# A change to a kernel

A Trainium2 kernel in Tile. Each change is traced through the code before it is run; then its result is given, and at the end why.

## The inputs

The reference program's inputs, by name, type and shape:

~~~text
x: float32 [128, 32, 512]
itok_B_78_3631: int32 [128]
L0_cond_log_dt: float32 [32]
L0_cond_C: float32 [32, 64, 2]
L0_cond_log_A_real: float32 [32, 64]
L0_cond_A_imag: float32 [32, 64]
L0_cond_D: float32 [32]
L0_ffn_gate_w: float32 [16, 512]
L0_ffn_bias: float32 [16]
L0_ffn_Wg: float32 [16, 256, 512]
L0_ffn_Wu: float32 [16, 256, 512]
L0_ffn_Wd: float32 [16, 512, 256]
L0_ffn_Sg: float32 [256, 512]
L0_ffn_Su: float32 [256, 512]
L0_ffn_Sd: float32 [512, 256]
~~~

## The kernel

This version passes the check below.

~~~python
import math
from contextlib import ExitStack
import numpy as np
import concourse.bass as bass
import concourse.tile as tile
from concourse import mybir
from concourse.masks import make_identity
from concourse._compat import with_exitstack
F32 = mybir.dt.float32
BF16 = mybir.dt.bfloat16
F16 = mybir.dt.float16
I32 = mybir.dt.int32
AF = mybir.ActivationFunctionType
ALU = mybir.AluOpType
AX = mybir.AxisListType
PSUM = bass.MemoryType.PSUM
SYNC = mybir.DependencyInfo(mybir.DependencyClass.Sync, mybir.DependencyReason.DATA)
P = 128
B, H, L, N = 128, 32, 512, 64
E, TOPK, I = 16, 4, 256
KT = L // P
IT = I // P
HB = 4
NB = H // HB
TB = HB * P
NC2 = H * N // P
PAD = P
YW = L + E
R = 3
SPARE = 16
AHEAD = 4
NT = (B * H * TOPK - E) // P + E
WSZ = 2 * KT * I + IT * L
TWO_PI = 2.0 * math.pi
C1 = 6.28125
C2 = math.floor((TWO_PI - C1) * 2.0**20) / 2.0**20
C3 = TWO_PI - C1 - C2
LN2_1 = 45426.0 / 65536.0
LN2_2 = math.log(2.0) - LN2_1
SERIES = [1.0 / math.factorial(n) for n in range(7, 0, -1)]
LA, LB = 32, 16
ROUND = 1.5 * 2.0**23
@with_exitstack
def ssm_moe_kernel(
    ctx: ExitStack,
    tc: tile.TileContext,
    x: bass.AP,
    length: bass.AP,
    log_dt: bass.AP,
    c_ri: bass.AP,
    log_a: bass.AP,
    a_imag: bass.AP,
    d_skip: bass.AP,
    gate_w: bass.AP,
    bias: bass.AP,
    w_all: bass.AP,
    out: bass.AP,
):
    nc = tc.nc
    WD = 2 * KT * I
    const = ctx.enter_context(tc.tile_pool(name="const", bufs=1))
    big = ctx.enter_context(tc.tile_pool(name="big", bufs=1))
    xp = ctx.enter_context(tc.tile_pool(name="xp", bufs=2))
    fp = ctx.enter_context(tc.tile_pool(name="fp", bufs=2))
    sp = ctx.enter_context(tc.tile_pool(name="sp", bufs=2))
    d1 = ctx.enter_context(tc.tile_pool(name="d1", bufs=1, space=bass.MemoryType.DRAM))
    ps_m = ctx.enter_context(tc.tile_pool(name="ps_m", bufs=2, space=PSUM))
    ps_g = ctx.enter_context(tc.tile_pool(name="ps_g", bufs=2, space=PSUM))
    ps_u = ctx.enter_context(tc.tile_pool(name="ps_u", bufs=2, space=PSUM))
    ps_o = ctx.enter_context(tc.tile_pool(name="ps_o", bufs=2, space=PSUM))
    conv = ctx.enter_context(ExitStack())
    ks1 = conv.enter_context(tc.tile_pool(name="ks1", bufs=1))
    yp = conv.enter_context(tc.tile_pool(name="yp", bufs=2))
    def small(name, shape, src, dtype=F32):
        t = const.tile(shape, dtype, tag=name, name=name)
        nc.sync.dma_start(out=t, in_=src)
        return t
    logs = const.tile([P, 2, NC2], F32, tag="logs", name="logs")
    for j in range(2):
        nc.sync.dma_start(
            out=logs[j * N : (j + 1) * N, 0, :], in_=log_dt[j].partition_broadcast(N)
        )
    nc.sync.dma_start(out=logs[:, 1, :], in_=log_a)
    aim = small("aim", [P, NC2], a_imag)
    cc = small("cc", [P, 2, NC2], c_ri)
    dsk = const.tile([LA, H, LB], F32, tag="dsk", name="dsk")
    nc.gpsimd.memset(dsk, 0.0)
    nc.sync.dma_start(out=dsk[LA - 1 : LA, :, LB - 1], in_=d_skip)
    len_row_i = small("len_row_i", [P, B], length.partition_broadcast(P), I32)
    len_col_i = small("len_col_i", [P, 1], length.unsqueeze(1), I32)
    bias_b = small("bias_b", [P, E], bias.partition_broadcast(P))
    gw = small("gw", [P, KT, E], gate_w)
    yT = big.tile([P, KT, H * P], F32, tag="yT", name="yT")
    ring = big.tile([P, R, WSZ], F32, tag="ring", name="ring")
    ring_flat = ring.rearrange("p r w -> p (r w)")
    w_sh = ring[:, R - 1, :]
    y_rows = d1.tile([B * H, YW], F32, tag="y_rows", name="y_rows")
    out_bh = out[: B * H, :].rearrange("(b h) l -> b h l", h=H)
    def load_x(tb, name):
        t = xp.tile([P, HB, L], F32, tag="x", name=f"{name}{tb}")
        nc.sync.dma_start(out=t, in_=x[:, tb * HB : (tb + 1) * HB, :])
        return t
    ident = const.tile([P, P], F32, tag="ident", name="ident")
    make_identity(nc, ident)
    def iota(name, pattern, base, mult=0, shape=None):
        t = const.tile(shape or [P, pattern[0][1]], F32, tag=name, name=name)
        nc.gpsimd.iota(
            t,
            pattern,
            base=base,
            channel_multiplier=mult,
            allow_small_or_imprecise_dtypes=True,
        )
        return t
    lpos = iota("lpos", [[-1, L]], L - 1)
    cpos = iota("cpos", [[1, P]], 0)
    tpos = iota("tpos", [[1, NT]], 0)
    epos = iota("epos", [[1, E]], 0)
    ppos = iota("ppos", [[0, 1]], 0, 1)
    lab = const.tile([P, LA + LB], F32, tag="lab", name="lab")
    for part, n, step in ((lab[:, :LA], LA, LB), (lab[:, LA:], LB, 1)):
        nc.gpsimd.iota(
            part,
            [[-step, n]],
            base=step * (n - 1),
            channel_multiplier=0,
            allow_small_or_imprecise_dtypes=True,
        )
    half_pi = const.tile([P, 1], F32, tag="half_pi", name="half_pi")
    nc.gpsimd.memset(half_pi, math.pi / 2)
    ones = const.tile([P, P], BF16, tag="ones", name="ones")
    nc.gpsimd.memset(ones, 1.0)
    before = const.tile([P, E, E], BF16, tag="before", name="before")
    nc.gpsimd.memset(before, 1.0)
    nc.gpsimd.affine_select(
        out=before,
        in_=before,
        compare_op=ALU.is_gt,
        fill=0.0,
        base=0,
        pattern=[[1, E], [-1, E]],
        channel_multiplier=0,
    )
    upto = const.tile([E, E], BF16, tag="upto", name="upto")
    nc.gpsimd.memset(upto, 1.0)
    nc.gpsimd.affine_select(
        out=upto,
        in_=upto,
        compare_op=ALU.is_ge,
        fill=0.0,
        base=0,
        pattern=[[1, E]],
        channel_multiplier=-1,
    )
    less = const.tile([E, P], BF16, tag="less", name="less")
    nc.gpsimd.memset(less, -float(KT - 1))
    run_on = const.tile([P, E, H], F32, tag="run_on", name="run_on")
    nc.gpsimd.memset(run_on, 1.0)
    nc.gpsimd.memset(run_on[:, :, 0:1], 0.0)
    len_col = const.tile([P, 1], F32, tag="len_col", name="len_col")
    nc.vector.tensor_copy(len_col, len_col_i)
    key_row = const.tile([P, B], F32, tag="key_row", name="key_row")
    nc.vector.tensor_copy(key_row, len_row_i)
    key_col = const.tile([P, 1], F32, tag="key_col", name="key_col")
    for key, raw, own in ((key_row, key_row, cpos), (key_col, len_col, ppos)):
        nc.vector.tensor_scalar(key, raw, 0.0, float(L), ALU.max, ALU.min)
        nc.vector.scalar_tensor_tensor(key, key, float(P), own, ALU.mult, ALU.subtract)
    longer = const.tile([P, B], BF16, tag="longer", name="longer")
    nc.vector.tensor_scalar(longer, key_row, key_col, None, ALU.is_lt)
    reach = const.tile([P, KT], BF16, tag="reach", name="reach")
    nc.vector.memset(reach, 1.0)
    for n in range(1, KT):
        nc.vector.tensor_scalar(
            reach[:, n : n + 1], len_col, float(n * P), None, ALU.is_gt
        )
    def ptile(name):
        return const.tile([P, NC2], F32, tag=name, name=name)
    def reduce_angle(r, k):
        nc.vector.tensor_scalar(k, r, 1.0 / TWO_PI, ROUND, ALU.mult, ALU.add)
        nc.vector.tensor_scalar(k, k, ROUND, None, ALU.subtract)
        for part in (C1, C2, C3):
            nc.vector.scalar_tensor_tensor(r, k, -part, r, ALU.mult, ALU.add)
        nc.vector.tensor_scalar(r, r, -math.pi, math.pi, ALU.max, ALU.min)
    def exp_parts(v, q, k, s):
        nc.vector.tensor_scalar(v, v, -87.0, 88.0, ALU.max, ALU.min)
        nc.vector.tensor_scalar(k, v, 1.0 / math.log(2.0), ROUND, ALU.mult, ALU.add)
        nc.vector.tensor_scalar(k, k, ROUND, None, ALU.subtract)
        for part in (LN2_1, LN2_2):
            nc.vector.scalar_tensor_tensor(v, k, -part, v, ALU.mult, ALU.add)
        nc.vector.tensor_scalar(q, v, SERIES[0], None, ALU.mult)
        for c in SERIES[1:]:
            nc.vector.scalar_tensor_tensor(q, q, c, v, ALU.add, ALU.mult)
        nc.vector.tensor_scalar(s, k, 127.0, 2.0**23, ALU.add, ALU.mult)
    def exp_into(dst, v, name):
        shape = list(v.shape)
        k, q = (ks1.tile(shape, F32, tag=f"exp_{t}", name=f"{name}_{t}") for t in "kq")
        s = ks1.tile(shape, I32, tag="exp_s", name=f"{name}_s")
        exp_parts(v, q, k, s)
        nc.vector.scalar_tensor_tensor(dst, q, 1.0, s.bitcast(F32), ALU.add, ALU.mult)
    NX = LA + LB
    CHUNKS = ((0, 2), (2, 4), (6, 4), (10, 6))
    NMAX = max(n for _, n in CHUNKS)
    WMAX = NMAX * NX
    def wide(name, w, dtype=F32, most=WMAX):
        return ks1.tile([P, most], dtype, tag=name, name=f"{name}{w}")[:, :w]
    dn = const.tile([P, 2, NC2], F32, tag="dn", name="dn")
    exp_into(dn.rearrange("p a c -> p (a c)"), logs.rearrange("p a c -> p (a c)"), "dn")
    dt, nar = dn[:, 0, :], dn[:, 1, :]
    dta_r, dta_i = ptile("dta_r"), ptile("dta_i")
    nc.vector.scalar_tensor_tensor(dta_r, nar, -1.0, dt, ALU.mult, ALU.mult)
    nc.vector.tensor_mul(dta_i, aim, dt)
    f_r = ks1.tile([P, NC2, 2, LB], F32, tag="f_r", name="f_r")
    f_i = ks1.tile([P, NC2, 2, LB], F32, tag="f_i", name="f_i")
    nc.gpsimd.memset(f_r, 0.0)
    nc.gpsimd.memset(f_i, 0.0)
    zero = const.tile([2 * NMAX, PAD], F32, tag="zero", name="zero")
    nc.gpsimd.memset(zero, 0.0)
    def waves(c0, n, lead):
        w = lead + n * NX
        v, r, k, q = (wide(t, w) for t in ("wv", "wr", "wk", "wq"))
        s, mag = wide("ws", w, I32), wide("wm", w)
        def pairs(t):
            return t[:, lead:].rearrange("p (c x) -> p c x", x=NX)
        by_l = lab.unsqueeze(1).to_broadcast([P, n, NX])
        nc.vector.tensor_mul(
            pairs(r), by_l, dta_i[:, c0 : c0 + n].unsqueeze(2).to_broadcast([P, n, NX])
        )
        nc.gpsimd.tensor_mul(
            pairs(v), by_l, dta_r[:, c0 : c0 + n].unsqueeze(2).to_broadcast([P, n, NX])
        )
        if lead:
            nc.vector.tensor_copy(r[:, :lead], dta_i)
            nc.vector.tensor_copy(v[:, :lead], dta_r)
        reduce_angle(r, k)
        nc.vector.scalar_tensor_tensor(k, r, -1.0, r, ALU.mult, ALU.max)
        nc.scalar.activation(k, k, AF.Sin, bias=half_pi, scale=-1.0)
        half = None
        if lead:
            half = ptile("half")
            nc.scalar.activation(half, r[:, :lead], AF.Sin, scale=0.5)
        nc.scalar.activation(r, r, AF.Sin)
        exp_parts(v, q, wide("we", w), s)
        s = s.bitcast(F32)
        nc.vector.scalar_tensor_tensor(mag, q, 1.0, s, ALU.add, ALU.mult)
        return tuple(pairs(t) for t in (mag, k, r)), (mag, q, s, r, half)
    first, (mag, q, s, r, half) = waves(*CHUNKS[0], NC2)
    t0, t1, t2, t3 = (ptile(f"t{i}") for i in range(4))
    ex, em1, er, ei = mag[:, :NC2], ptile("em1"), ptile("er"), ptile("ei")
    nc.vector.tensor_mul(t1, q[:, :NC2], s[:, :NC2])
    nc.vector.scalar_tensor_tensor(em1, s[:, :NC2], -1.0, t1, ALU.add, ALU.add)
    nc.vector.tensor_mul(t0, half, half)
    nc.vector.scalar_tensor_tensor(t0, t0, -2.0, ex, ALU.mult, ALU.mult)
    nc.vector.tensor_add(er, t0, em1)
    nc.vector.tensor_mul(ei, ex, r[:, :NC2])
    c_r, c_i = cc[:, 0, :], cc[:, 1, :]
    nr, ni = ptile("nr"), ptile("ni")
    nc.vector.tensor_mul(t0, c_r, er)
    nc.vector.tensor_mul(t1, c_i, ei)
    nc.vector.tensor_sub(nr, t0, t1)
    nc.vector.tensor_mul(t0, c_r, ei)
    nc.vector.tensor_mul(t1, c_i, er)
    nc.vector.tensor_add(ni, t0, t1)
    rd, m0, m1 = ptile("rd"), ptile("m0"), ptile("m1")
    nc.gpsimd.tensor_mul(m0, nar, nar)
    nc.gpsimd.tensor_mul(m1, aim, aim)
    nc.gpsimd.tensor_add(m0, m0, m1)
    nc.vector.reciprocal(rd, m0)
    nc.vector.tensor_mul(t0, ni, aim)
    nc.vector.tensor_mul(t1, nr, nar)
    nc.vector.tensor_sub(t0, t0, t1)
    nc.vector.tensor_mul(t2, ni, nar)
    nc.vector.tensor_mul(t3, nr, aim)
    nc.vector.tensor_add(t2, t2, t3)
    ct_r, ct_i = ptile("ct_r"), ptile("ct_i")
    nc.vector.scalar_tensor_tensor(ct_r, t0, 2.0, rd, ALU.mult, ALU.mult)
    nc.vector.scalar_tensor_tensor(ct_i, t2, 2.0, rd, ALU.mult, ALU.mult)
    kd_of, strip = {}, {}
    def kernels(c0, n, mag, cos, sin):
        cs = slice(c0, c0 + n)
        for j in range(2):
            rows = slice(j * N, (j + 1) * N)
            nc.vector.tensor_mul(f_r[rows, cs, j, :], cos[rows, :, LA:], mag[rows, :, LA:])
            nc.gpsimd.tensor_mul(f_i[rows, cs, j, :], sin[rows, :, LA:], mag[rows, :, LA:])
        shape = [P, n, LA]
        e_r, e_i, g_r, g_i, g_t = (
            wide(t, n * LA, most=NMAX * LA).rearrange("p (c a) -> p c a", a=LA)
            for t in ("ge_r", "ge_i", "gg_r", "gg_i", "gg_t")
        )
        nc.vector.tensor_mul(e_r, cos[:, :, :LA], mag[:, :, :LA])
        nc.gpsimd.tensor_mul(e_i, sin[:, :, :LA], mag[:, :, :LA])
        by_r = ct_r[:, cs].unsqueeze(2).to_broadcast(shape)
        by_i = ct_i[:, cs].unsqueeze(2).to_broadcast(shape)
        nc.vector.tensor_mul(g_r, e_r, by_r)
        nc.gpsimd.tensor_mul(g_t, e_i, by_i)
        nc.vector.tensor_add(g_r, g_r, g_t)
        nc.vector.tensor_mul(g_i, e_r, by_i)
        nc.gpsimd.tensor_mul(e_i, e_i, by_r)
        nc.vector.tensor_sub(g_i, g_i, e_i)
        pk = ps_o.tile([P, n, 2 * LB], F32, tag="o", name=f"pk{c0}")
        for c in range(n):
            for g, f in ((g_r, f_r), (g_i, f_i)):
                nc.tensor.matmul(
                    pk[:LA, c, :],
                    lhsT=g[:, c, :],
                    rhs=f[:, c0 + c, :, :].rearrange("p j b -> p (j b)"),
                    start=(f is f_r),
                    stop=(f is f_i),
                )
        krow = ks1.tile([LA, 2 * NMAX, LB], F32, tag="krow", name=f"krow{c0}")[:, : 2 * n, :]
        nc.vector.tensor_add(
            krow,
            pk[:LA, :, :].rearrange("a c (j b) -> a (c j) b", j=2),
            dsk[:, 2 * c0 : 2 * (c0 + n), :],
        )
        kd = d1.tile([2 * n, L + PAD], F32, tag=f"kd{c0}", name=f"kd{c0}")
        nc.sync.dma_start(out=kd[:, L:], in_=zero[: 2 * n, :])
        nc.sync.dma_start(out=kd[:, :L].rearrange("h (a b) -> a h b", a=LA), in_=krow)
        for h in range(2 * c0, 2 * (c0 + n)):
            kd_of[h] = kd[h - 2 * c0 : h - 2 * c0 + 1, :]
    def kernel_strip(tb):
        s = ks1.tile([P, HB, L], F32, tag="strip", name=f"strip{tb}", bufs=2)
        each = 1 if tb == 0 else HB
        for q in range(0, HB, each):
            kd = kd_of[tb * HB + q]
            nc.sync.dma_start(
                out=s[:, q : q + each, :],
                in_=bass.AP(kd.tensor, kd.offset, [[1, P], [PAD + L, each], [1, L]]),
            )
        strip[tb] = s
    def convolve(tb, q, xb, yb):
        h = tb * HB + q
        px = ps_m.tile([P, KT, P], F32, tag="m", name=f"px{h}")
        for jt in range(KT):
            nc.tensor.transpose(px[:, jt, :], xb[:, q, jt * P : (jt + 1) * P], ident)
        xT = xp.tile([P, KT, P], F32, tag="xT", name=f"xT{h}")
        nc.scalar.copy(xT, px)
        py = ps_g.tile([P, L], F32, tag="g", name=f"py{h}")
        for jt in range(KT):
            nc.tensor.matmul(
                py[:, : L - jt * P],
                lhsT=xT[:, jt, :],
                rhs=strip[tb][:, q, jt * P :],
                start=(jt == 0),
                stop=(jt == KT - 1),
            )
        nc.vector.scalar_tensor_tensor(
            yb[:, q, :L], lpos, len_col, py, ALU.is_lt, ALU.mult
        )
        pt = ps_u.tile([P, KT, P], F32, tag="u", name=f"pt{h}")
        for kt in range(KT):
            nc.tensor.transpose(pt[:, kt, :], yb[:, q, kt * P : (kt + 1) * P], ident)
        nc.scalar.copy(yT[:, :, h * P : (h + 1) * P], pt)
    sel = const.tile([P, E, H], F32, tag="sel", name="sel")
    rank_all = const.tile([P, H, E], F32, tag="rank_all", name="rank_all")
    def route(tb, yb):
        hs = slice(tb * HB, (tb + 1) * HB)
        pg = ps_o.tile([P, 512], F32, tag="o", name=f"pg{tb}")
        for q in range(HB):
            h = tb * HB + q
            for lt in range(KT):
                nc.tensor.matmul(
                    pg[:, q * E : (q + 1) * E],
                    lhsT=yT[:, lt, h * P : (h + 1) * P],
                    rhs=gw[:, lt, :],
                    start=(lt == 0),
                    stop=(lt == KT - 1),
                )
        s = sp.tile([P, HB, E], F32, tag="s", name=f"s{tb}")
        neg = sp.tile([P, HB * E], F32, tag="neg", name=f"neg{tb}")
        nc.vector.tensor_scalar(neg, pg[:, : HB * E], -1.0, None, ALU.mult)
        s_flat = s.rearrange("p q e -> p (q e)")
        exp_into(neg, neg, f"sig{tb}")
        nc.vector.tensor_scalar(neg, neg, 1.0, None, ALU.add)
        nc.vector.reciprocal(s_flat, neg)
        nc.vector.tensor_add(s, s, bias_b.unsqueeze(1).to_broadcast([P, HB, E]))
        other = s.unsqueeze(2).to_broadcast([P, HB, E, E])
        own = s.unsqueeze(3).to_broadcast([P, HB, E, E])
        gt = ks1.tile([P, HB, E, E], BF16, tag="gt", name=f"gt{tb}")
        eq = ks1.tile([P, HB, E, E], BF16, tag="eq", name=f"eq{tb}")
        nc.vector.tensor_tensor(gt, other, own, ALU.is_gt)
        nc.vector.tensor_tensor(eq, other, own, ALU.is_equal)
        nc.vector.tensor_mul(eq, eq, before.unsqueeze(1).to_broadcast([P, HB, E, E]))
        nc.vector.tensor_add(gt, gt, eq)
        rank = rank_all[:, hs, :]
        nc.vector.tensor_reduce(rank, gt, AX.X, ALU.add)
        nc.vector.tensor_scalar(
            sel[:, :, hs].rearrange("p e q -> p q e"), rank, float(TOPK), None, ALU.is_lt
        )
        nc.vector.scalar_tensor_tensor(s, rank, float(TOPK), s, ALU.is_lt, ALU.mult)
        tot = sp.tile([P, HB], F32, tag="tot", name=f"tot{tb}")
        nc.vector.tensor_reduce(tot, s, AX.X, ALU.add)
        nc.vector.tensor_scalar(tot, tot, 1e-20, None, ALU.add)
        inv = sp.tile([P, HB], F32, tag="inv", name=f"inv{tb}")
        nc.vector.reciprocal(inv, tot)
        nc.vector.tensor_mul(
            yb[:, :, L:], s, inv.unsqueeze(2).to_broadcast([P, HB, E])
        )
        nc.sync.dma_start(
            out=y_rows.rearrange("(b h) w -> b h w", h=H)[:, hs, :], in_=yb
        )
    def shared(tb):
        ts = slice(tb * TB, (tb + 1) * TB)
        xb = load_x(tb, "xr")
        z = fp.tile([P, IT, TB], F32, tag="z", name=f"z{tb}")
        for it in range(IT):
            pg = ps_g.tile([P, TB], F32, tag="g", name=f"g{tb}_{it}")
            pu = ps_u.tile([P, TB], F32, tag="u", name=f"u{tb}_{it}")
            for ps, w0 in ((pg, 0), (pu, I)):
                for kt in range(KT):
                    c0 = kt * 2 * I + w0 + it * P
                    nc.tensor.matmul(
                        ps,
                        lhsT=w_sh[:, c0 : c0 + P],
                        rhs=yT[:, kt, ts],
                        start=(kt == 0),
                        stop=(kt == KT - 1),
                    )
            sg = fp.tile([P, TB], F32, tag="sg", name=f"sg{tb}_{it}")
            nc.scalar.activation(sg, pg, AF.Silu)
            nc.vector.tensor_mul(z[:, it, :], sg, pu)
        for q in range(HB):
            po = ps_o.tile([P, L], F32, tag="o", name=f"o{tb}_{q}")
            for it in range(IT):
                c0 = WD + it * L
                nc.tensor.matmul(
                    po,
                    lhsT=z[:, it, q * P : (q + 1) * P],
                    rhs=w_sh[:, c0 : c0 + L],
                    start=(it == 0),
                    stop=(it == IT - 1),
                )
            nc.vector.tensor_add(xb[:, q, :], po, xb[:, q, :])
        return nc.sync.dma_start(out=out_bh[:, tb * HB : (tb + 1) * HB, :], in_=xb)
    def ctile(name, shape, dtype=F32):
        return cst.tile(shape, dtype, tag=name, name=name)
    def floor_div(out_, in_, by, n):
        nc.vector.tensor_scalar(
            out_, in_, 1.0 / by, -(by - 1) / (2.0 * by), ALU.mult, ALU.add
        )
        nc.vector.tensor_scalar(out_, out_, ROUND, None, ALU.add)
        nc.vector.tensor_scalar(out_, out_, ROUND, None, ALU.subtract)
    made = {}
    def slots():
        cnt = ctile("cnt", [P, E], BF16)
        cnt_f = ctile("cnt_f", [P, E])
        nc.vector.tensor_reduce(cnt_f, sel, AX.X, ALU.add)
        nc.vector.tensor_copy(cnt, cnt_f)
        yield
        pe = ps_m.tile([E, KT], F32, tag="m", name="pe")
        nc.tensor.matmul(pe, lhsT=cnt, rhs=reach, start=True, stop=True)
        many = ctile("many", [E, KT])
        nc.vector.tensor_copy(many, pe)
        nu, nu_b = ctile("nu", [E, 2]), ctile("nu_b", [E, 2], BF16)
        ntl, used = nu[:, 0:1], nu[:, 1:2]
        nc.vector.tensor_scalar(ntl, many[:, 0:1], float(P - 1), None, ALU.add)
        floor_div(ntl, ntl, P, 1)
        nc.vector.tensor_scalar(used, ntl, 0.0, None, ALU.is_gt)
        nc.vector.tensor_copy(nu_b, nu)
        pt = ps_m.tile([E, 2], F32, tag="m", name="pt_e")
        nc.tensor.matmul(pt, lhsT=upto, rhs=nu_b, start=True, stop=True)
        ends = ctile("ends", [E, 2])
        nc.vector.tensor_copy(ends, pt)
        tend, uend = ends[:, 0:1], ends[:, 1:2]
        tstart = ctile("tstart", [E, 1])
        nc.vector.tensor_sub(tstart, tend, ntl)
        first_slot = ctile("first_slot", [E, E], BF16)
        nc.vector.tensor_scalar(
            first_slot, ident[:E, :E], tstart, float(P), ALU.mult, ALU.mult
        )
        base = ps_m.tile([P, E], F32, tag="m", name="base")
        nc.tensor.matmul(base, lhsT=longer, rhs=cnt, start=True, stop=False)
        nc.tensor.matmul(base, lhsT=ones[:E, :], rhs=first_slot, start=False, stop=True)
        pos = ctile("pos", [P, E, H])
        nc.vector.tensor_tensor_scan(
            pos.rearrange("p e h -> p (e h)"),
            run_on.rearrange("p e h -> p (e h)"),
            sel.rearrange("p e h -> p (e h)"),
            0.0,
            ALU.mult,
            ALU.add,
        )
        nc.vector.tensor_sub(pos, pos, sel)
        nc.vector.tensor_add(pos, pos, base.unsqueeze(2).to_broadcast([P, E, H]))
        slot = ctile("slot", [P, TOPK, H])
        pick = ctile("pick", [P, H, E])
        for k in range(TOPK):
            nc.vector.scalar_tensor_tensor(
                pick, rank_all, float(k), pos.rearrange("p e h -> p h e"), ALU.is_equal, ALU.mult
            )
            nc.vector.tensor_reduce(slot[:, k, :], pick, AX.X, ALU.add)
        stl, srow = ctile("stl", [P, TOPK, H]), ctile("srow", [P, TOPK, H])
        floor_div(stl, slot, P, TOPK * H)
        nc.vector.scalar_tensor_tensor(srow, stl, -float(P), slot, ALU.mult, ALU.add)
        t_e = tpos[:E, :]
        marks = ctile("marks", [E, KT + 1, NT], BF16)
        upto_n = ctile("upto_n", [E, KT - 1])
        nc.vector.tensor_scalar(
            upto_n, many[:, 1:], 1.0 / P, tstart, ALU.mult, ALU.add
        )
        nc.vector.tensor_scalar(marks[:, 0, :], t_e, tend, None, ALU.is_ge)
        nc.vector.tensor_scalar(marks[:, KT, :], t_e, tstart, None, ALU.is_lt)
        for n in range(1, KT):
            nc.vector.tensor_scalar(
                marks[:, n, :], t_e, upto_n[:, n - 1 : n], None, ALU.is_lt
            )
        used_b = ctile("used_b", [E, P], BF16)
        nc.vector.tensor_scalar(used_b, ones[:E, :], used, None, ALU.mult)
        pr = ps_m.tile([P, 3, NT], F32, tag="m", name="pr")
        nc.tensor.matmul(pr[:, 0, :], lhsT=ones[:E, :], rhs=marks[:, 0, :], start=True, stop=True)
        nc.tensor.matmul(pr[:, 1, :], lhsT=used_b, rhs=marks[:, 0, :], start=True, stop=True)
        for n in range(1, KT):
            nc.tensor.matmul(
                pr[:, 2, :], lhsT=ones[:E, :], rhs=marks[:, n, :], start=(n == 1), stop=False
            )
        nc.tensor.matmul(pr[:, 2, :], lhsT=less, rhs=marks[:, KT, :], start=False, stop=True)
        rows3 = ctile("rows3", [P, 3, NT])
        nc.scalar.copy(rows3, pr)
        num = rows3[:, 1, :]
        ntk = ctile("ntk", [P, NT], I32)
        nc.vector.tensor_scalar(ntk, rows3[:, 2, :], 1.0, None, ALU.add)
        texp = ctile("texp", [P, NT])
        nc.vector.tensor_scalar(texp, rows3[:, 0, :], float(E - 1), None, ALU.min)
        nc.vector.tensor_scalar(
            marks[:, 1, :], num[:E, :], float(R - 1), uend, ALU.add, ALU.is_ge
        )
        nc.vector.tensor_scalar(marks[:, 2, : R - 1], t_e[:, : R - 1], uend, None, ALU.is_ge)
        pl = ps_m.tile([P, 2, NT], F32, tag="m", name="pl")
        nc.tensor.matmul(pl[:, 0, :], lhsT=ones[:E, :], rhs=marks[:, 1, :], start=True, stop=True)
        nc.tensor.matmul(
            pl[:, 1, : R - 1], lhsT=ones[:E, :], rhs=marks[:, 2, : R - 1], start=True, stop=True
        )
        lexp, lexp0 = ctile("lexp", [1, NT], I32), ctile("lexp0", [1, R - 1], I32)
        nc.vector.tensor_scalar(lexp, pl[:1, 0, :], float(E - 1), None, ALU.min)
        nc.vector.tensor_scalar(lexp0, pl[:1, 1, : R - 1], float(E - 1), None, ALU.min)
        def trow(name, dtype=F32):
            return ctile(name, [1, NT], dtype)
        def mod_r(dst, src, add):
            nc.vector.tensor_scalar(
                dst, src, 1.0 / R, add / R - (R - 1) / (2.0 * R), ALU.mult, ALU.add
            )
            nc.vector.tensor_scalar(dst, dst, ROUND, None, ALU.add)
            nc.vector.tensor_scalar(dst, dst, ROUND, -float(R), ALU.subtract, ALU.mult)
            nc.vector.scalar_tensor_tensor(dst, src, float(add), dst, ALU.add, ALU.add)
        place, first = trow("place"), trow("first")
        woff, loff, load = trow("woff", I32), trow("loff", I32), trow("load", I32)
        mod_r(place, num[:1, :], 0)
        nc.vector.tensor_scalar(woff, place, float(WSZ), None, ALU.mult)
        mod_r(place, num[:1, :], R - 1)
        nc.vector.tensor_scalar(loff, place, float(WSZ), None, ALU.mult)
        nc.vector.memset(first, 1.0)
        nc.vector.tensor_tensor(first[:, 1:], num[:1, 1:], num[:1, : NT - 1], ALU.is_gt)
        nc.vector.scalar_tensor_tensor(
            load, pl[:1, 0, :], float(E), first, ALU.is_lt, ALU.mult
        )
        fresh = trow("fresh", I32)
        nc.vector.tensor_copy(fresh, first)
        made.update(
            texp=texp, woff=woff, load=load, loff=loff, lexp=lexp, lexp0=lexp0, ntk=ntk, fresh=fresh
        )
        yield
        HALF = B * H // 2
        tok = ctile("tok", [P, H])
        nc.gpsimd.iota(
            tok,
            [[1, H]],
            base=-HALF,
            channel_multiplier=H,
            allow_small_or_imprecise_dtypes=True,
        )
        nc.vector.scalar_tensor_tensor(tok, tok, 0.0, tok, ALU.is_ge, ALU.add)
        cpos_h, tpos_h = ctile("cpos_h", [P, P], F16), ctile("tpos_h", [P, NT], F16)
        nc.vector.tensor_copy(cpos_h, cpos)
        nc.vector.tensor_copy(tpos_h, tpos)
        pa = ps_m.tile([P, NT], F32, tag="m", name="pa")
        n = 0
        for h in range(H):
            for k in range(TOPK):
                rows = sp.tile([P, P], F16, tag="rows", name=f"rows{h}_{k}", bufs=4)
                cols = sp.tile([P, NT], F16, tag="cols", name=f"cols{h}_{k}", bufs=4)
                nc.vector.tensor_scalar(
                    rows, cpos_h, srow[:, k, h : h + 1], None, ALU.is_equal
                )
                nc.vector.tensor_scalar(
                    cols,
                    tpos_h,
                    stl[:, k, h : h + 1],
                    tok[:, h : h + 1],
                    ALU.is_equal,
                    ALU.mult,
                )
                nc.tensor.matmul(
                    pa, lhsT=rows, rhs=cols, start=(n == 0), stop=(n == H * TOPK - 1)
                )
                n += 1
                if n % 22 == 0:
                    yield
        empty, row, late = ctile("empty", [P, NT]), ctile("row", [P, NT]), ctile("late", [P, NT])
        get, put = ctile("get", [P, NT], I32), ctile("put", [P, NT], I32)
        nc.vector.tensor_scalar(empty, pa, 0.0, None, ALU.is_equal)
        nc.vector.tensor_scalar(late, pa, 0.0, None, ALU.is_gt)
        nc.vector.scalar_tensor_tensor(row, pa, float(HALF), late, ALU.add, ALU.subtract)
        nc.vector.tensor_copy(get, row)
        spare = ctile("spare", [P, SPARE, SPARE])
        nc.gpsimd.iota(
            spare,
            [[0, SPARE], [P, SPARE]],
            base=B * H - HALF,
            channel_multiplier=1,
            allow_small_or_imprecise_dtypes=True,
        )
        nc.vector.tensor_mul(empty, empty, spare.rearrange("p a b -> p (a b)")[:, :NT])
        nc.vector.tensor_add(put, empty, row)
        made.update(get=get, put=put)
    kernels(*CHUNKS[0], *first)
    kernel_strip(0)
    xb = load_x(0, "x")
    nc.sync.dma_start(out=w_sh, in_=w_all[E])
    later = list(CHUNKS[1:])
    for tb in range(NB):
        yb = yp.tile([P, HB, YW], F32, tag="yb", name=f"yb{tb}")
        x_next = load_x(tb + 1, "x") if tb + 1 < NB else None
        for q in range(HB):
            convolve(tb, q, xb, yb)
        if later:
            c0, n = later.pop(0)
            kernels(c0, n, *waves(c0, n, 0)[0])
        if tb + 1 < NB:
            kernel_strip(tb + 1)
        route(tb, yb)
        xb = x_next
    conv.close()
    cst = ctx.enter_context(tc.tile_pool(name="cst", bufs=1))
    gp = ctx.enter_context(tc.tile_pool(name="gp", bufs=2))
    inits, making = [], slots()
    for tb in range(NB):
        inits.append(shared(tb))
        next(making, None)
    for _ in making:
        pass
    get, put, texp, woff, load, loff, lexp, lexp0, ntk, fresh = (
        made[t]
        for t in "get put texp woff load loff lexp lexp0 ntk fresh".split()
    )
    def dep(of, on, why):
        tc.add_manual_dep(of.ins, on.ins.name, SYNC, reason=why)
    def load_expert(e, dst, cond=None):
        return nc.sync.dma_start(
            out=dst, in_=w_all[bass.ds(e, 1)].rearrange("o p w -> p (o w)"), cond=cond
        )
    loads = []
    yg, yt, wts, zs, w0s, k_ts = {}, {}, {}, {}, {}, {}
    adds, marks = inits, {}
    def gather(t):
        yg[t] = gp.tile([P, YW], F32, tag="yg", name=f"yg{t}", bufs=AHEAD + 2)
        nc.gpsimd.indirect_dma_start(
            out=yg[t],
            out_offset=None,
            in_=y_rows[:, :],
            in_offset=bass.IndirectOffsetOnAxis(ap=get[:, t : t + 1], axis=0),
        )
    def tokens(t):
        pt = ps_m.tile([P, KT, P], F32, tag="m", name=f"gt{t}")
        for kt in range(KT):
            nc.tensor.transpose(pt[:, kt, :], yg[t][:, kt * P : (kt + 1) * P], ident)
        yt[t] = gp.tile([P, KT, P], F32, tag="yt", name=f"yt{t}")
        nc.scalar.copy(yt[t], pt)
        wts[t] = gp.tile([P, 1], F32, tag="wt", name=f"wt{t}")
        junk = gp.tile([P, E], F32, tag="junk", name=f"junk{t}")
        nc.vector.scalar_tensor_tensor(
            junk, epos, texp[:, t : t + 1], yg[t][:, L:], ALU.is_equal, ALU.mult, accum_out=wts[t]
        )
    def in_ring(t, mm):
        for other in loads[t + 1 :]:
            tc.declare_no_dep(mm.ins, other.ins, reason="another place of the ring")
        dep(mm, loads[t], "the tile's expert")
    def registers(t):
        w0s[t] = nc.tensor.value_load(
            woff[0:1, t : t + 1], min_val=0, max_val=(R - 1) * WSZ
        )
        k_ts[t] = nc.tensor.value_load(ntk[0:1, t : t + 1], min_val=1, max_val=KT)
    def inner(t):
        pgu = ps_g.tile([P, 2 * I], F32, tag="g", name=f"gu{t}")
        k_t = k_ts[t]
        def products(n):
            for q in range(KT - n, KT):
                mm = nc.tensor.matmul(
                    pgu,
                    lhsT=yt[t][:, q, :],
                    rhs=ring_flat[:, bass.ds(w0s[t] + q * 2 * I, 2 * I)],
                    start=(q == KT - n),
                    stop=(q == KT - 1),
                )
                in_ring(t, mm)
        with tc.If(k_t > 2) as many:
            with tc.If(k_t > 3) as all4:
                products(4)
            with all4.Else():
                products(3)
        with many.Else():
            with tc.If(k_t > 1) as two:
                products(2)
            with two.Else():
                products(1)
        sg = gp.tile([P, I], F32, tag="sgt", name=f"sgt{t}")
        nc.scalar.activation(sg, pgu[:, :I], AF.Silu)
        zs[t] = gp.tile([P, I], F32, tag="zt", name=f"zt{t}")
        nc.vector.scalar_tensor_tensor(zs[t], pgu[:, I:], wts[t], sg, ALU.mult, ALU.mult)
    def turn(t):
        pz = ps_u.tile([P, IT, P], F32, tag="u", name=f"pz{t}")
        for it in range(IT):
            nc.tensor.transpose(pz[:, it, :], zs[t][:, it * P : (it + 1) * P], ident)
        zs[t] = gp.tile([P, IT, P], F32, tag="zT", name=f"zT{t}")
        nc.vector.tensor_copy(zs[t], pz)
    def outer(t):
        po = ps_o.tile([P, L], F32, tag="o", name=f"po{t}")
        for it in range(IT):
            mm = nc.tensor.matmul(
                po,
                lhsT=zs[t][:, it, :],
                rhs=ring_flat[:, bass.ds(w0s[t] + WD + it * L, L)],
                start=(it == 0),
                stop=(it == IT - 1),
            )
            in_ring(t, mm)
        ob = gp.tile([P, L], F32, tag="ob", name=f"ob{t}", bufs=3)
        nc.vector.tensor_copy(ob, po)
        add = nc.gpsimd.indirect_dma_start(
            out=out,
            out_offset=bass.IndirectOffsetOnAxis(ap=put[:, t : t + 1], axis=0),
            in_=ob,
            in_offset=None,
            compute_op=ALU.add,
        )
        dep(add, marks[t], "the rows it adds to")
        for other in adds:
            tc.declare_no_dep(add.ins, other.ins, reason="other rows, or behind the mark")
        adds.append(add)
    def order(t):
        new = nc.sync.value_load(fresh[0:1, t : t + 1], min_val=0, max_val=1)
        with tc.If(new > 0):
            wait = nc.sync.nop()
            for other in adds:
                dep(wait, other, "the rows they add to")
        marks[t] = nc.sync.nop()
    with tc.manual_schedule(engines=None):
        for j in range(R - 1):
            e = nc.sync.value_load(lexp0[0:1, j : j + 1], min_val=0, max_val=E - 1)
            loads.append(load_expert(e, ring[:, j, :]))
        for t in range(AHEAD):
            gather(t)
        for step in range(NT + 2):
            if step + AHEAD < NT:
                gather(step + AHEAD)
            else:
                nc.gpsimd.nop()
            if step >= 2:
                order(step - 2)
                turn(step - 2)
            if step < NT:
                tokens(step)
            if 1 <= step <= NT:
                inner(step - 1)
            if step >= 2:
                outer(step - 2)
            if step < NT:
                registers(step)
            if 1 <= step < NT:
                t = step - 1
                e = nc.sync.value_load(lexp[0:1, t : t + 1], min_val=0, max_val=E - 1)
                at = nc.sync.value_load(loff[0:1, t : t + 1], min_val=0, max_val=(R - 1) * WSZ)
                go = nc.sync.value_load(load[0:1, t : t + 1], min_val=0, max_val=1)
                ld = load_expert(e, ring_flat[:, bass.ds(at, WSZ)], go)
                for other in loads:
                    tc.declare_no_dep(ld.ins, other.ins, reason="another place of the ring")
                loads.append(ld)
def _laid_out(inputs):
    a = {k: np.asarray(v) for k, v in inputs.items()}
    wg, wu, wd = (
        np.concatenate([a[f"L0_ffn_W{k}"], a[f"L0_ffn_S{k}"][None]], axis=0) for k in "gud"
    )
    rows = E + 1
    wg, wu = (
        w[..., ::-1].reshape(rows, I, KT, P).transpose(0, 3, 2, 1) for w in (wg, wu)
    )
    wgu = np.concatenate([wg, wu], axis=3).reshape(rows, P, KT * 2 * I)
    wd = wd.reshape(rows, L, IT, P).transpose(0, 3, 2, 1).reshape(rows, P, IT * L)
    laid = {
        "x": a["x"],
        "length": a["itok_B_78_3631"],
        "log_dt": a["L0_cond_log_dt"].reshape(NC2, 2).T,
        "c_ri": a["L0_cond_C"].reshape(NC2, P, 2).transpose(1, 2, 0),
        "log_a": a["L0_cond_log_A_real"].reshape(NC2, P).T,
        "a_imag": a["L0_cond_A_imag"].reshape(NC2, P).T,
        "d_skip": a["L0_cond_D"].reshape(1, H),
        "gate_w": a["L0_ffn_gate_w"][:, ::-1].reshape(E, KT, P).transpose(2, 1, 0),
        "bias": a["L0_ffn_bias"],
        "w_all": np.concatenate([wgu, wd], axis=2),
    }
    return {k: np.ascontiguousarray(v) for k, v in laid.items()}
def kernel(**inputs):
    import concourse.bacc as bacc
    from concourse.bass_utils import run_bass_kernel_spmd
    nc = bacc.Bacc("TRN2", target_bir_lowering=False, num_devices=1)
    arrays, args = {}, []
    for name, a in _laid_out(inputs).items():
        arrays[f"in_{name}"] = a
        args.append(
            nc.dram_tensor(
                f"in_{name}", a.shape, mybir.dt.from_np(a.dtype), kind="ExternalInput"
            ).ap()
        )
    args.append(nc.dram_tensor("out_0", (B * H + SPARE * P, L), F32, kind="ExternalOutput").ap())
    with tile.TileContext(nc) as tc:
        ssm_moe_kernel(tc, *args)
    r = run_bass_kernel_spmd(nc, [arrays], core_ids=[0])
    return np.asarray(r.results[0]["out_0"])[: B * H].reshape(B, H, L)
~~~

## The check

Each version is built for the chip and then run in the instruction-level simulator with its race detector on. The run must end, and the outputs must be finite and agree with the reference within bounds. A version can fail by a data race, a semaphore race, a deadlock, NaN or inf, wrong values, a read of memory that it has not written, or a refusal by the build. The simulator fills memory that was never written with NaN and refuses most reads of bytes that still belong to an earlier tile. Tile gives a tile its slot at its first write; tiles of one tag take their slots in the order in which the code first writes them, while other ready work may be reordered; a deadlock over slots is found when the kernel is built.

## Change 1, to the kernel above

~~~diff
--- before.py
+++ after.py
@@ -30,6 +30,7 @@
 SPARE = 16
 AHEAD = 4
 NT = (B * H * TOPK - E) // P + E
+NT_MIN = B * H * TOPK // P
 WSZ = 2 * KT * I + IT * L
 TWO_PI = 2.0 * math.pi
 C1 = 6.28125
@@ -554,8 +555,10 @@
         )
         fresh = trow("fresh", I32)
         nc.vector.tensor_copy(fresh, first)
+        full = trow("full", I32)
+        nc.vector.tensor_scalar(full, rows3[:1, 0, :], float(E), None, ALU.is_lt)
         made.update(
-            texp=texp, woff=woff, load=load, loff=loff, lexp=lexp, lexp0=lexp0, ntk=ntk, fresh=fresh
+            texp=texp, woff=woff, load=load, loff=loff, lexp=lexp, lexp0=lexp0, ntk=ntk, fresh=fresh, full=full
         )
         yield
         HALF = B * H // 2
@@ -637,9 +640,9 @@
         next(making, None)
     for _ in making:
         pass
-    get, put, texp, woff, load, loff, lexp, lexp0, ntk, fresh = (
+    get, put, texp, woff, load, loff, lexp, lexp0, ntk, fresh, full = (
         made[t]
-        for t in "get put texp woff load loff lexp lexp0 ntk fresh".split()
+        for t in "get put texp woff load loff lexp lexp0 ntk fresh full".split()
     )
     def dep(of, on, why):
         tc.add_manual_dep(of.ins, on.ins.name, SYNC, reason=why)
@@ -748,7 +751,7 @@
             loads.append(load_expert(e, ring[:, j, :]))
         for t in range(AHEAD):
             gather(t)
-        for step in range(NT + 2):
+        def turn_of(step):
             if step + AHEAD < NT:
                 gather(step + AHEAD)
             else:
@@ -773,6 +776,18 @@
                 for other in loads:
                     tc.declare_no_dep(ld.ins, other.ins, reason="another place of the ring")
                 loads.append(ld)
+        for step in range(NT_MIN + 2):
+            turn_of(step)
+        def rest(step):
+            if step == NT + 2:
+                return
+            _, (some,) = nc.values_load_multi_w_load_instructions(
+                full[0:1, step - 2 : step - 1], min_val=0, max_val=1
+            )
+            with tc.If(some > 0):
+                turn_of(step)
+                rest(step + 1)
+        rest(NT_MIN + 2)
 def _laid_out(inputs):
     a = {k: np.asarray(v) for k, v in inputs.items()}
     wg, wu, wd = (
~~~

### Trace

1. The diff, hunk by hunk.
- `NT_MIN = B * H * TOPK // P` = 16384/128 = 128. `NT` = (16384−16)//128 + 16 = 127 + 16 = 143.
- New tile `full` [1, 143] I32 in pool `cst`, written by VectorE from `rows3[:1, 0, :]`, and passed through `made`.
- The unpacking adds `full`.
- The loop body becomes `turn_of(step)`, with its text unchanged.
- Steps 0..129 run straight. Steps 130..144 sit in nested `tc.If(some > 0)` blocks, each on a register load of `full[step-2]`. Touched: tags `yg` (6 slots), `yt`, `wt`, `junk`, `sgt`, `zt`, `zT`, `ob`, PSUM tags m, g, u, o, `w0s`, `k_ts`, `marks`, `loads`, `adds`.

2. The value of `full`. `marks[:, 0, :]` is `t_e >= tend`, and `pr[:, 0, :]` sums it over the 16 experts with `ones[:E, :]`. So `rows3[0, 0, t]` counts the experts whose tiles end at or before t. It is below 16 exactly when t < T, where T = `tend[15]` is the number of tiles in use. Who writes before the read? `nc.scalar.copy(rows3, pr)` fills all three rows earlier, and `rows3[:, 0, :]` is only read by `texp`. The `tensor_scalar` writes all 143 entries, 1.0 or 0.0 converted to I32 in SBUF on partition 0, which is legal for VectorE. Growth is 572 bytes.

3. Range of T. Ranks are made distinct by `before`, so every token selects exactly 4 experts and the counts sum to 16384. T = Σ ceil(c_e/128) lies between 128 and 143. Tiles 0..127 are therefore always used. The straight loop ends at step 129 with `outer(127)`, so `NT_MIN + 2` is the right count.

4. Indices of `rest`. Step 130 reads `full[128]`, step 137 reads `full[135]`, step 144 reads `full[142]`, the last column. `rest(145)` returns on `step == NT + 2`. No access is out of bounds.

5. Is any used tile dropped? Step s runs `order(s-2)`, `turn(s-2)`, `outer(s-2)`, `inner(s-1)`, `tokens(s)` and `registers(s)`, and it runs iff s−2 < T together with all earlier steps. `full` is monotone, so the nesting loses nothing. Take T = 135: steps up to 136 run. Tile 134 gets `tokens` at 134, `inner` at 135 and `outer` at 136. With T = 128 nothing past 129 runs and `outer(127)` is done. With T = 143 all steps run. Tiles t ≥ T have `pa` = 0, so `put` = `empty*spare + row` = (4096−2048+...) + 2048 ≥ 4096: spare rows, which `[: B * H]` cuts off. Skipping them leaves the result intact.

6. Expert loads. The load at step s uses t = s−1 and fetches expert number `num[t] + 2`, gated by `load`. A used tile's expert was requested when the expert two places earlier began, which is at an earlier step, and by step 5 that step ran. For t ≥ T, `num` equals the used count, so `pl[0]` = 16 and `load` = 0; the skipped loads were empty anyway.

7. Manual dependencies across the blocks. `loads` starts with 2 entries and step s appends index s+1. `dep(mm, loads[t])` in `inner(t)` at step t+1 names a load from step t−1, or from the prologue. At step 130, `inner(129)` waits on the load of step 128 and `outer(128)` on that of step 127, both outside the If and always issued. At step 137, `inner(136)` waits on step 135's load, in an enclosing block. Could an instruction wait on a producer in a skipped block? Every `dep` names an instruction traced earlier, and by the recursion `turn_of(step); rest(step + 1)` an earlier instruction lies in straight code, in an enclosing block, or in this block. The one sibling construct, `tc.If(new > 0)` in `order`, holds only `wait`, which nothing names; `dep(add, marks[t])` uses the nop after it. No wait is left unmet by a skip.

8. Slots across the boundary. `yg` has 6 slots. At step 130, `gather(134)` needs the slot of `yg[128]`, whose last readers are in `tokens(128)` at step 128, outside. At the end of step 129, `yg[130..133]`, `yt[129]`, `wts[129]` and `zs[128]` are live, and their readers lie inside the If. `yt[130]` needs the slot of `yt[128]`, last read in `inner(128)` at step 129. `zt129` takes the slot of `zt127`, read in `turn(127)` at step 129. `wt130` takes that of `wt128`, read at step 129. At step 137, each reuse points to a reader in an enclosing block that has already been traced. Nothing is allocated after the outermost If closes, so a release held to the end of a block blocks no later write. Each reuse distance matches the straight loop, and no cycle appears in the printed lines. How the builder places a release for a tile written in an outer block, last read in a nested one, and reused one level deeper is not printed.

9. Registers. `w0s[128]` is loaded at step 128 and used in `outer(128)` inside the first If. `w0s[129]` and `k_ts[129]` likewise cross in. TensorE loads them in straight code before the branch, so they hold valid values. At depth 15, `some` is needed only at its branch, and the live set on TensorE stays at about three `w0s`/`k_ts` values plus one. `nc.values_load_multi_w_load_instructions` names no engine, and its body is not printed. It reads `full`, written before the expert phase, as an ordinary tracked read. `min_val=0, max_val=1` matches the data from step 2.

10. Transfers in flight at a skip. With T = 135, gathers up to `gather(140)` land in `yg`, and those from `gather(137)` on are never read; each reads `y_rows` row `get` = 2048 or a real row, all written by `route`. The accumulating DMAs to `out` are ordered by `dep(wait, other, "the rows they add to")` over all of `adds` whenever `fresh` is 1, and that code moves unchanged with its step. The Trainium skill (DMA: Bandwidth & Descriptors) says an accumulate must wait for an earlier DMA on the same bytes. Two tiles of one expert hold different tokens. The spare rows repeat every 16 tiles; `ob` with 3 slots makes add t+16 follow the completion of add t+13's predecessors on each slot in turn, and skipping only removes such writes.

11. Weighing. Values, bounds and expert loads close by steps 2 to 6. The riskiest new accesses are the reads inside the nested blocks of tiles and loads produced outside them, such as `inner(129)` on `yt[129]` and `loads[129]`. The nesting `turn_of(step)` then `rest(step + 1)` inside `with tc.If(some > 0)` closes them, because every producer dominates its consumer. The residual risk is a build refusal or a slot deadlock from 17-deep nesting, which the printed lines do not show. The version should pass.

Verdict before the run: it passes the check (chance of passing: 66 in 100).

### Result

The version deadlocked.

~~~text
DeadlockException: Deadlock detected!
Tile yg135_16188 (needed by I-16187, BassTileConditionalBlock from kernel.py::787) is waiting for a slot of tag 'yg' of pool 'gp' (bufs=6); only 5 of that tag's slots are held (by yg130_15643, yg131_15746, yg132_15849, yg133_15952, yg134_16070), but this control-flow block can't start until as many are free as its body uses.
If the tiles on a line above must be live at the same time, raise bufs= for their tag or give some of them another tag.
  line 828, in kernel: with tile.TileContext(nc) as tc:
~~~

## Trying a fix

The block that needs `yg135` begins with `gather(135)`, so it is step 131's `tc.If(some > 0)`, inside step 130's. It finds `yg130` to `yg134` held: five of six slots, one free. `tokens(130)` precedes it, yet `yg130` is still held; likely a tile from outside step 130's block is released only when that block closes. The body, with its nested steps, writes `yg135` to `yg142`, and must fit before it starts. Step 130's block cannot close first, so nothing frees a slot. `rest(step + 1)` inside the `If` set this off; `yt`, `wt`, `zt`, `zT` and `ob` cross blocks likewise. More `bufs` would only feed the nesting. A repair must let every block close with its tiles dead: one complete tile per sibling block.

~~~diff
--- before.py
+++ after.py
@@ -753,5 +753,5 @@
             gather(t)
         def turn_of(step):
-            if step + AHEAD < NT:
+            if step + AHEAD < NT_MIN:
                 gather(step + AHEAD)
             else:
@@ -760,14 +760,16 @@
                 order(step - 2)
                 turn(step - 2)
-            if step < NT:
+            if step < NT_MIN:
                 tokens(step)
-            if 1 <= step <= NT:
+            if 1 <= step <= NT_MIN:
                 inner(step - 1)
             if step >= 2:
                 outer(step - 2)
-            if step < NT:
+            if step < NT_MIN:
                 registers(step)
-            if 1 <= step < NT:
-                t = step - 1
+            if 1 <= step <= NT_MIN:
+                fetch(step - 1)
+        def fetch(t):
+            if t < NT - 1:
                 e = nc.sync.value_load(lexp[0:1, t : t + 1], min_val=0, max_val=E - 1)
                 at = nc.sync.value_load(loff[0:1, t : t + 1], min_val=0, max_val=(R - 1) * WSZ)
@@ -779,14 +781,21 @@
         for step in range(NT_MIN + 2):
             turn_of(step)
-        def rest(step):
-            if step == NT + 2:
-                return
+        done = nc.sync.nop()
+        for other in adds:
+            dep(done, other, "the rows they add to")
+        for t in range(NT_MIN, NT):
             _, (some,) = nc.values_load_multi_w_load_instructions(
-                full[0:1, step - 2 : step - 1], min_val=0, max_val=1
+                full[0:1, t : t + 1], min_val=0, max_val=1
             )
+            marks[t] = done
             with tc.If(some > 0):
-                turn_of(step)
-                rest(step + 1)
-        rest(NT_MIN + 2)
+                gather(t)
+                tokens(t)
+                registers(t)
+                inner(t)
+                turn(t)
+                outer(t)
+                adds.pop()
+            fetch(t)
 def _laid_out(inputs):
     a = {k: np.asarray(v) for k, v in inputs.items()}
~~~

The straight loop drains tiles 0 to 127; each later block then writes one `yg` and reads it inside, so no `yg` crosses a block edge. `fetch` keeps the gated loads in straight code, with `loads[t]` still traced before `inner(t)`. `done` orders the earlier adds; `adds.pop()` leaves the tail's adds to Tile's own tracking of `out`. The new risk is dependencies between sibling blocks and indirect DMAs in a block that may be skipped. A pass is somewhat likelier than not. Chance of passing: 64 in 100.

The patched version passed the check.

The run confirms that complete tiles per sibling block build and pass; it was not run on a chip. The patch cures the fault but takes the last tiles out of the software pipeline, and it also orders adds of one expert. "`zT` and `ob` cross blocks likewise" is false: each is written and read within one step. "with its nested steps" and the held release were guesses, and "More `bufs` would only feed the nesting" was untested. "A repair must let every block close with its tiles dead" is too strict: the message asks only for enough free slots, and itself names `bufs`.

## Why change 1 failed

As the message puts it, this control-flow block can't start until as many of that tag's slots are free as its body uses. A tile written before the block and read inside it cannot give its slot back first. For the block of step 131, `yg131` to `yg134` are such tiles; `yg130` was last read in `tokens(130)`, before that block, and why it is still held is not printed. How many slots the body asks for, and how nested steps count, is not printed. Before the change every `gather` stood in straight code, so slots could be freed between steps.

On a chip. The build stops while the instructions are being ordered, so no program exists and nothing reaches a chip.

The trace in hindsight. Step 8 raised the right question and closed it wrongly: "Nothing is allocated after the outermost If closes, so a release held to the end of a block blocks no later write." The later writes lie inside the blocks, because `rest(step + 1)` is called within `with tc.If(some > 0)`. "Each reuse distance matches the straight loop" assumed that slots are taken and freed per instruction across a block edge.

The step counted `yg` only at step 130. Steps 131 and 132 would have shown tiles still live into the block of step 131, and `gather(136)` needing the slot of a tile that had crossed into the enclosing block. Step 11's "every producer dominates its consumer" settles data order, not slot supply. It also tied the risk of a slot deadlock to 17-deep nesting, where the code reaches 16 levels with the blocks in `order` and `inner`; by the tile that the message names, the build stopped at the second level. The patched version has no pipelined tile that crosses the edge of a `tc.If(some > 0)` block.

Step 7 calls `tc.If(new > 0)` the one sibling construct, but `inner` also holds `tc.If(k_t > 2)` with its nested branches; no `dep` waits on the matmuls there, so the step's conclusion stands.

To carry over. When rotating tiles are written inside a `tc.If` block, count for each tag, at the block's entry, the slots still held by earlier tiles against the slots that its body uses, and allow for those of the blocks nested in it.
